# Four cross-attention layers with expert routing and gated feed-forward networks

A Trainium2 kernel in raw Bass, and a series of changes to it. Each change is traced through the code, then its result is given.

The kernel keeps the activations of 32 batches in `core.x` in SBUF and runs four layers over them, each with cross-attention, normalisation, routing for the first three layers, and a feed-forward network of experts. Each phase is an `nc.Block()` in which each queue it uses, of Sync, Vector, Scalar and Tensor, has its own instruction stream, and the setup block also uses the Pool queue for constants. Matmul results pass through PSUM tensors such as `core.bankA`, `core.bankS`, `core.bankT` and `core.bankO`, which Vector and Scalar read out into SBUF. Within a block, a hand-over between engines is a counted semaphore: the producing instruction carries `then_inc`, and the consumer waits for a value, which in loops is derived from the batch or trip index. Semaphores are cleared and released by `give_back` between layers, and the final block stores `core.x` to `out`.

## The inputs

The reference program's inputs, by name, type and shape:

~~~text
x: float32 [32, 128, 128]
ctx_1024: float32 [32, 128, 128]
mask_BxS2_ff1: float32 [32, 128]
mask_Bx1xS2_bf1: bool [32, 1, 128]
mask_1x1xSxS2_ff0: float32 [1, 1, 128, 128]
mask_BxS2_ik0: int32 [32, 128]
g_xattn: float32 [4]
g_ffn: float32 [4]
L0_xattn_Wq: float32 [128, 128]
L0_xattn_bq: float32 [128]
L0_xattn_Wk: float32 [128, 128]
L0_xattn_bk: float32 [128]
L0_xattn_Wv: float32 [128, 128]
L0_xattn_bv: float32 [128]
L0_xattn_Wo: float32 [128, 128]
L0_xattn_bo: float32 [128]
L0_ffn_Wg: float32 [8, 128]
L0_ffn_bg: float32 [8]
L0_ffn_bias: float32 [8]
L0_ffn_W1: float32 [8, 512, 128]
L0_ffn_b1: float32 [8, 512]
L0_ffn_W2: float32 [8, 128, 512]
L0_ffn_b2: float32 [8, 128]
L0_ffn_Ws1: float32 [512, 128]
L0_ffn_bs1: float32 [512]
L0_ffn_Ws2: float32 [128, 512]
L0_ffn_bs2: float32 [128]
L1_xattn_wq: float32 [128, 128]
L1_xattn_wk: float32 [128, 128]
L1_xattn_wv: float32 [128, 128]
L1_xattn_ln_gamma: float32 [128]
L1_xattn_ln_beta: float32 [128]
L1_xattn_dense_w: float32 [128, 128]
L1_xattn_dense_b: float32 [128]
L1_ffn_Wr: float32 [128, 8]
L1_ffn_br: float32 [8]
L1_ffn_W1: float32 [8, 128, 256]
L1_ffn_b1: float32 [8, 256]
L1_ffn_W2: float32 [8, 256, 128]
L1_ffn_b2: float32 [8, 128]
L2_xattn_Wq: float32 [128, 128]
L2_xattn_bq: float32 [128]
L2_xattn_Wk: float32 [128, 128]
L2_xattn_bk: float32 [128]
L2_xattn_Wv: float32 [128, 128]
L2_xattn_bv: float32 [128]
L2_xattn_Wo: float32 [128, 128]
L2_xattn_bo: float32 [128]
L2_ffn_router_w: float32 [8, 128]
L2_ffn_w1: float32 [8, 128, 512]
L2_ffn_b1: float32 [8, 512]
L2_ffn_w2: float32 [8, 512, 128]
L2_ffn_b2: float32 [8, 128]
L3_xattn_Wq: float32 [128, 128]
L3_xattn_bq: float32 [128]
L3_xattn_Wk: float32 [128, 128]
L3_xattn_bk: float32 [128]
L3_xattn_Wv: float32 [128, 128]
L3_xattn_bv: float32 [128]
L3_xattn_Wo: float32 [128, 128]
L3_xattn_bo: float32 [128]
L3_ffn_w1: float32 [128, 512]
L3_ffn_b1: float32 [512]
L3_ffn_w2: float32 [512, 128]
L3_ffn_b2: float32 [128]
~~~

## The kernel

This version passes the check below. Parts that the changes do not touch are left out, as marked.

~~~python
import numpy as np
import concourse.bass as bass
from concourse import mybir
from contextlib import ExitStack
F32 = mybir.dt.float32
I32 = mybir.dt.int32
U8 = mybir.dt.uint8
ALU = mybir.AluOpType
ACT = mybir.ActivationFunctionType
AX = mybir.AxisListType.X
P = 128
D = 128
NB = 32
HEADS = 16
HD = D // HEADS
GROUPS = 4
PER = HEADS // GROUPS
E = 8
BLOCK = 4
NBLK = NB // BLOCK
CAPACITY = 768
EPS = 1e-5
EPS_LN1 = 1e-6
EPS_K = 1e-6
NEG = 1e9
class Batch:
    def __init__(self, i, c):
        self.i, self.c = i, c
        self.n = i * 2 + c if not isinstance(i, int) else 2 * i + c
        self.slot = c % 2
        self.turn = i + c // 2
    def shift(self, k):
        return Batch(self.i, self.c + k)
def wait(eng, sem, value):
    if isinstance(value, int) and value <= 0:
        return
    eng.wait_ge(sem, value)
def pipelined(eng, step):
    step(Batch(0, -1), False, False, True)
    step(Batch(0, 0), False, True, True)
    step(Batch(0, 1), True, True, True)
    step(Batch(0, 2), True, True, True)
    with eng.Fori(0, (NB - 4) // 2) as i:
        for u in (0, 1):
            step(Batch(i, 3 + u), True, True, True)
    step(Batch(0, NB - 1), True, True, False)
    step(Batch(0, NB), True, False, False)
def tile_of(t, n, w=D):
    if isinstance(n, int):
        return t[:, n * w:(n + 1) * w]
    return t[:, bass.ds(n * w, w)]
def moments(nc, dve, chain, base, stats, mean, var, total, gap):
    s = stats.rearrange("p (n c) -> p n c", c=6)
    nc.vector.tensor_tensor(mean, s[:, :, 1], s[:, :, 4], ALU.add)
    nc.vector.tensor_tensor(gap, s[:, :, 1], s[:, :, 4], ALU.subtract)
    nc.vector.tensor_tensor(total, s[:, :, 2], s[:, :, 5], ALU.add).then_inc(chain, 1)
    dve.wait_ge(chain, base + 1)
    nc.vector.tensor_scalar(mean, mean, 0.5, None, ALU.mult)
    nc.vector.scalar_tensor_tensor(out=gap, in0=gap, scalar=0.25, in1=gap, op0=ALU.mult, op1=ALU.mult).then_inc(chain, 1)
    dve.wait_ge(chain, base + 2)
    nc.vector.scalar_tensor_tensor(out=var, in0=total, scalar=1.0 / D, in1=gap, op0=ALU.mult, op1=ALU.add).then_inc(chain, 1)
    dve.wait_ge(chain, base + 3)
def rebuild_norm_scale(nc, sem, core, eps):
    chain, ready, root = sem("chain"), sem("var_ready"), sem("root_ready")
    done = sem("rstd_ready")
    with nc.Block() as block:
        @block.vector
        def _(dve):
            moments(nc, dve, chain, 0, core.stats[:], core.mean[:], core.var[:], core.half_sum[:], core.half_gap[:])
            nc.vector.tensor_scalar(core.rstd[:], core.var[:], eps, None, ALU.add).then_inc(ready, 1)
            dve.wait_ge(root, 1)
            nc.vector.reciprocal(core.rstd[:], core.root[:]).then_inc(done, 1)
            dve.wait_ge(done, 1)
        @block.scalar
        def _(act):
            act.wait_ge(ready, 1)
            nc.scalar.activation(core.root[:], core.rstd[:], ACT.Sqrt).then_inc(root, 1)
def softmax_attention(nc, sem, core, w, masked, src):
    ctx_in = [sem("ctx_in0"), sem("ctx_in1")]
# ... lines 80 to 89 left out
    A, S, T, O = core.bankA, core.bankS, core.bankT, core.bankO
    q_norm = float(HD) ** -0.5
    with nc.Block() as block:
        @block.sync
        def _(sp):
            def load(b):
                wait(sp, proj, b.n - 1)
                sp.dma_start(core.ctxT[b.slot][:], core.ctxT_dram[bass.ds(b.n, 1) if not isinstance(b.n, int) else slice(b.n, b.n + 1)]
                             .rearrange("o d t -> d (o t)")).then_inc(ctx_in[b.slot], 16)
            load(Batch(0, 0))
            load(Batch(0, 1))
            with sp.Fori(0, (NB - 2) // 2) as i:
                for u in (0, 1):
                    load(Batch(i, 2 + u))
        @block.vector
        def _(dve):
            def step(b, back, middle, front):
# ... lines 107 to 117 left out
                if middle:
                    for hf in range(2):
# ... lines 120 to 129 left out
                        nc.vector.tensor_reduce(out=m, in_=source.rearrange("p (h k) -> p h k", k=P), op=ALU.max,
                                                axis=AX).then_inc(top, 1)
                        wait(dve, top, b.n * 2 + hf + 1)
                        nc.vector.tensor_tensor(half.rearrange("p (h k) -> p h k", k=P), source.rearrange("p (h k) -> p h k", k=P),
                                                m.rearrange("p (h o) -> p h o", o=1).to_broadcast([P, 8, P]), ALU.subtract).then_inc(shifted, 1)
# ... lines 135 to 175 left out
        def _(act):
            def step(b, back, middle, front):
                n, c = b.shift(1), b.shift(-1)
                if back:
                    for g in range(GROUPS):
                        wait(act, turned, c.n * 4 + g + 1)
                        wait(act, mixed, c.n * 4 + g - 1)
                        nc.scalar.activation(core.probsT[g % 2][:], T[g % 2][:], ACT.Copy).then_inc(probs_out, 1)
                if front:
                    wait(act, xnT_ready, n.n + 1)
                    nc.scalar.activation(core.xnT1[:], A[:, 0:128], ACT.Copy).then_inc(xnT_out, 1)
                if back:
                    wait(act, oT_ready, c.n + 1)
                    nc.scalar.activation(core.oT[:], O[:, 256:384], ACT.Copy).then_inc(oT_out, 1)
                if middle:
                    for hf in range(2):
                        wait(act, shifted, b.n * 2 + hf + 1)
                        half = core.probs[b.slot][:, hf * 1024:(hf + 1) * 1024]
                        nc.scalar.activation(half, half, ACT.Exp).then_inc(expd, 1)
                if front:
                    wait(act, v_out, n.n + 1)
                    wait(act, scores, n.n * 2)
                    for g in range(GROUPS):
                        r = slice(32 * g, 32 * g + 32)
                        nc.scalar.activation(core.qz[r, g * P:(g + 1) * P], A[r, 128:256], ACT.Identity,
                                             bias=w.bq[r, 0:1], scale=q_norm).then_inc(q_out, 1)
            pipelined(act, step)
        @block.tensor
        def _(pe):
            def step(b, back, middle, front):
# ... lines 206 to 215 left out
                def turn(g):
                    wait(pe, expd, c.n * 2 + g // 2 + 1)
                    wait(pe, probs_out, c.n * 4 + g - 1)
                    for s in range(PER):
                        h = g * PER + s
                        last = nc.tensor.transpose(T[g % 2][:, s * P:(s + 1) * P], core.probs[c.slot][:, h * P:(h + 1) * P], core.ident[:])
                    last.then_inc(turned, 1)
                def mix(g):
                    wait(pe, probs_out, c.n * 4 + g + 1)
                    for s in range(PER):
                        h = g * PER + s
                        last = nc.tensor.matmul(O[:, h * 9:h * 9 + 9], core.probsT[g % 2][:, s * P:(s + 1) * P],
                                                core.v[c.slot][:, h * 9:h * 9 + 9], start=True, stop=True)
                    last.then_inc(mixed, 1)
# ... lines 230 to 233 left out
                if front:
                    wait(pe, q_out, n.n * 4)
                    wait(pe, v_out, n.n)
                    wait(pe, xn_ready, n.n + 1)
                    nc.tensor.transpose(A[:, 0:128], core.xn[n.slot][:], core.ident[:]).then_inc(xnT_ready, 1)
                if back:
                    wait(pe, normed, c.n + 1)
                    nc.tensor.transpose(O[:, 256:384], core.o[:], core.ident[:]).then_inc(oT_ready, 1)
                if front:
# ... lines 243 to 245 left out
                    nc.tensor.matmul(A[:, 256:384], w.wk[:], core.ctxT[n.slot][:], start=True, stop=True)
                    nc.tensor.matmul(A[:, 384:512], core.ctxT[n.slot][:], w.wv[:], start=True, stop=True).then_inc(proj, 1)
                if back:
                    wait(pe, oT_out, c.n + 1)
                    nc.tensor.matmul(O[:, 384:512], core.oT[:], w.wo[:], start=True, stop=True).then_inc(y_ready, 1)
            pipelined(pe, step)
def linear_attention(nc, sem, core, w):
# ... lines 253 to 256 left out
    S, T, A, O = core.bankS, core.bankT, core.bankA, core.bankO
    B4 = BLOCK
    where = [S[0][:, 0:512], S[0][:, 512:1024], S[1][:, 0:512]]
    L = core.lin
    STEPS = 25
    with nc.Block() as block:
        @block.sync
        def _(sp):
            with sp.Fori(0, NB // B4) as r:
                wait(sp, proj, r)
                sp.dma_start(L.ctxT[:].rearrange("d (b t) -> d b t", b=B4),
                             core.ctxT_dram[bass.ds(r * B4, B4)].rearrange("b d t -> d b t")).then_inc(ctx_in, 16)
        @block.vector
        def _(dve):
            with dve.Fori(0, NB // B4) as r:
                done = [0]
                def link(ins):
                    done[0] += 1
                    ins.then_inc(chain, 1)
                    dve.wait_ge(chain, r * STEPS + done[0])
                for j in range(B4):
                    n = r * B4 + j
# ... lines 279 to 288 left out
                done[0] += 3
                nc.vector.tensor_scalar(L.var[:, 0:12], L.var[:, 0:12], EPS_LN1, None, ALU.add).then_inc(var_ready, 1)
                dve.wait_ge(root_ready, r * 2 + 1)
                link(nc.vector.reciprocal(L.rs[:, 0:12], L.root[:, 0:12]))
# ... lines 293 to 347 left out
                done[0] += 3
                nc.vector.tensor_scalar(L.var[:, 0:B4], L.var[:, 0:B4], EPS_LN1, None, ALU.add).then_inc(var_ready, 1)
                dve.wait_ge(root_ready, r * 2 + 2)
                link(nc.vector.reciprocal(L.rs[:, 0:B4], L.root[:, 0:B4]))
# ... lines 352 to 365 left out
        def _(act):
            with act.Fori(0, NB // B4) as r:
                act.wait_ge(xnT_ready, r + 1)
                nc.scalar.activation(L.xnT[:], A[:, 0:512], ACT.Copy).then_inc(xnT_out, 1)
                act.wait_ge(var_ready, r * 2 + 1)
                nc.scalar.activation(L.root[:, 0:12], L.var[:, 0:12], ACT.Sqrt).then_inc(root_ready, 1)
                act.wait_ge(qT_ready, r + 1)
                nc.scalar.activation(L.qT[:], S[1][:, 512:1024], ACT.Copy).then_inc(qT_out, 1)
                act.wait_ge(attT_ready, r + 1)
                nc.scalar.activation(L.attT[:], A[:, 0:512], ACT.Copy).then_inc(attT_out, 1)
                act.wait_ge(var_ready, r * 2 + 2)
                nc.scalar.activation(L.root[:, 0:B4], L.var[:, 0:B4], ACT.Sqrt).then_inc(root_ready, 1)
        @block.tensor
        def _(pe):
# ... lines 380 to 412 left out
def norm_and_route(nc, sem, core, w):
    xn_ready, xnT_ready, xnT_out, logit_ready, logit_out = (sem("xn_ready"), sem("xnT_ready"), sem("xnT_out"), sem("logit_ready"), sem("logit_out"))
    T, A = core.bankT, [core.bankA, core.bankO]
    routed = w.router is not None
    per = 2 if routed else 1
    with nc.Block() as block:
        @block.vector
        def _(dve):
            with dve.Fori(0, NB // 2) as i:
                for u in (0, 1):
                    n = Batch(i, u)
                    wait(dve, xnT_ready, n.n - 1) if u else wait(dve, xnT_ready, n.i * 2)
                    nc.vector.tensor_scalar(core.xn[u][:], tile_of(core.x, n.n), tile_of(core.mean, n.n, 1),
                                            tile_of(core.rstd, n.n, 1), ALU.subtract, ALU.mult).then_inc(xn_ready, 1)
                if routed:
                    for u in (0, 1):
                        n = Batch(i, u)
                        dve.wait_ge(logit_ready, n.n + 1)
                        nc.vector.tensor_tensor(tile_of(core.logits, n.n, E), A[u][:, 0:E], w.router_bias[:], ALU.add).then_inc(logit_out, 1)
        @block.scalar
        def _(act):
            with act.Fori(0, NB // 2) as i:
                for u in (0, 1):
                    n = Batch(i, u)
                    act.wait_ge(xnT_ready, n.n + 1)
                    if routed:
                        act.wait_ge(logit_ready, i * 2)
                        nc.scalar.activation(core.xnTs[u][:], T[u][:, 0:P], ACT.Copy).then_inc(xnT_out, 1)
                    nc.scalar.activation(tile_of(core.xnT, n.n), T[u][:, 0:P], ACT.Copy).then_inc(xnT_out, 1)
        @block.tensor
        def _(pe):
            with pe.Fori(0, NB // 2) as i:
                for u in (0, 1):
                    n = Batch(i, u)
                    pe.wait_ge(xn_ready, n.n + 1)
                    pe.wait_ge(xnT_out, i * (2 * per))
                    nc.tensor.transpose(T[u][:, 0:P], core.xn[u][:], core.ident[:]).then_inc(xnT_ready, 1)
                if routed:
                    for u in (0, 1):
                        n = Batch(i, u)
                        pe.wait_ge(xnT_out, n.n * 2 + 1)
                        pe.wait_ge(logit_out, i * 2)
                        nc.tensor.matmul(A[u][:, 0:E], core.xnTs[u][:], w.router[:], start=True, stop=True).then_inc(logit_ready, 1)
def route(nc, sem, core, kind, gate):
    chain, act_in, act_out, rank_in, rank_ready = sem("chain"), sem("act_in"), sem("act_out"), sem("rank_in"), sem("rank_ready")
    R = core.route
    N = NB * E
    v3 = lambda a: a[:].rearrange("p (n e) -> p n e", e=E)
    row = lambda a: a[:].rearrange("p (n o) -> p n o", o=1).to_broadcast([P, NB, E])
    tg = core.gate[:, gate:gate + 1]
    with nc.Block() as block:
        @block.vector
        def _(dve):
            done = [0]
            def link(ins):
                done[0] += 1
                ins.then_inc(chain, 1)
                dve.wait_ge(chain, done[0])
            def first_of_largest(out, values, top, mark, best):
                link(nc.vector.tensor_reduce(out=top[:], in_=v3(values), op=ALU.max, axis=AX))
                link(nc.vector.tensor_tensor(v3(mark), v3(values), row(top), ALU.is_equal))
                link(nc.vector.tensor_tensor(mark[:], mark[:], core.countdown[:], ALU.mult))
                link(nc.vector.tensor_reduce(out=best[:], in_=v3(mark), op=ALU.max, axis=AX))
                link(nc.vector.tensor_tensor(v3(out), v3(mark), row(best), ALU.is_equal))
            if kind == "top2":
                dve.wait_ge(act_out, 1)
                first_of_largest(R.one, R.prob, R.top, R.mark, R.best)
                link(nc.vector.tensor_scalar(R.left[:], R.one[:], -1.0, 1.0, ALU.mult, ALU.add))
                link(nc.vector.tensor_tensor(R.left[:], R.prob[:], R.left[:], ALU.mult))
                link(nc.vector.tensor_tensor(R.left[:], R.left[:], R.one[:], ALU.subtract))
                first_of_largest(R.two, R.left, R.top, R.mark, R.best)
                link(nc.vector.tensor_tensor(R.one[:], R.one[:], R.two[:], ALU.add))
                link(nc.vector.tensor_tensor(R.one[:], R.one[:], R.prob[:], ALU.mult))
            else:
                link(nc.vector.tensor_reduce(out=R.top[:], in_=v3(core.logits), op=ALU.max, axis=AX))
                nc.vector.tensor_tensor(v3(R.left), v3(core.logits), row(R.top), ALU.subtract).then_inc(act_in, 1)
                dve.wait_ge(act_out, 1)
                link(nc.vector.tensor_reduce(out=R.best[:], in_=v3(R.prob), op=ALU.add, axis=AX))
                link(nc.vector.reciprocal(R.top[:], R.best[:]))
                link(nc.vector.tensor_tensor(v3(R.prob), v3(R.prob), row(R.top), ALU.mult))
                first_of_largest(R.one, R.prob, R.top, R.mark, R.best)
                if kind == "capacity":
                    nc.vector.engine_nop().then_inc(rank_in, 1)
                    dve.wait_ge(rank_ready, 1)
                    link(nc.vector.memset(R.two[:], 0.0))
                    link(nc.vector.tensor_copy(R.two[:, E:N], core.bankT[1][:, 0:N - E]))
                    a, b = R.two, R.mark
                    for shift in (1, 2, 4, 8, 16):
                        k = shift * E
                        nc.vector.tensor_copy(b[:, 0:k], a[:, 0:k]).then_inc(chain, 1)
                        done[0] += 1
                        link(nc.vector.tensor_tensor(b[:, k:N], a[:, k:N], a[:, 0:N - k], ALU.add))
                        a, b = b, a
                    link(nc.vector.tensor_tensor(a[:], a[:], core.bankT[0][:, 0:N], ALU.add))
                    link(nc.vector.tensor_scalar(a[:], a[:], float(CAPACITY), None, ALU.is_le))
                    link(nc.vector.tensor_tensor(R.one[:], R.one[:], a[:], ALU.mult))
                link(nc.vector.tensor_tensor(R.one[:], R.one[:], R.prob[:], ALU.mult))
            link(nc.vector.tensor_scalar(core.weight[:], R.one[:], tg, None, ALU.mult))
        @block.scalar
        def _(act):
            if kind == "top2":
                nc.scalar.activation(R.prob[:], core.logits[:], ACT.Sigmoid).then_inc(act_out, 1)
            else:
                act.wait_ge(act_in, 1)
                nc.scalar.activation(R.prob[:], R.left[:], ACT.Exp).then_inc(act_out, 1)
        @block.tensor
        def _(pe):
            if kind == "capacity":
                pe.wait_ge(rank_in, 1)
                nc.tensor.matmul(core.bankT[0][:, 0:N], core.upper[:], R.one[:], start=True, stop=True)
                nc.tensor.matmul(core.bankT[1][:, 0:N], core.ones[:], R.one[:], start=True, stop=True).then_inc(rank_ready, 1)
def feed_forward(nc, sem, core, w):
    hidden, hidden_out, y_ready, y_read, added, stats_new = (
        sem("hidden"), sem("hidden_out"), sem("y_ready"), sem("y_read"), sem("added"), sem("stats_new"))
    C, X = w.chunks, w.experts
    H = core.bankS
    Y = core.bankT
    W = BLOCK * P
    tiles_at = BLOCK // C if C < BLOCK else 1
    def steps():
        return range(2 * X)
    with nc.Block() as block:
        @block.tensor
        def _(pe):
            with pe.Fori(0, NBLK // 2) as i:
                for j in range(2 * X + 1):
                    e, half = j % X, j // X
                    for c in range(C):
                        if j < 2 * X:
                            k = j * C + c
                            if k >= 2:
                                pe.wait_ge(hidden_out, i * (2 * X * C) + k - 1)
                            else:
                                pe.wait_ge(hidden_out, i * (2 * X * C))
                            nc.tensor.matmul(H[k % 2][:, 0:W], w.w1[:, (e * C + c) * P:(e * C + c + 1) * P],
                                             core.xnT[:, bass.ds(i * (2 * W) + half * W, W)], start=True, stop=True).then_inc(hidden, 1)
                        if j >= 1:
                            t = j - 1
                            f = t % X
                            if c == 0:
                                pe.wait_ge(hidden_out, i * (2 * X * C) + (t + 1) * C)
                                if t >= 2:
                                    pe.wait_ge(y_read, i * (2 * X) + t - 1)
                                else:
                                    pe.wait_ge(y_read, i * (2 * X))
                            for q in range(c * tiles_at, (c + 1) * tiles_at):
                                for cc in range(C):
                                    last = nc.tensor.matmul(Y[t % 2][:, q * D:(q + 1) * D], core.hidden[t % 2][:, cc * W + q * P:cc * W + (q + 1) * P],
                                                            w.w2[:, (f * C + cc) * D:(f * C + cc + 1) * D], start=(cc == 0), stop=(cc == C - 1))
                            if c == C - 1:
                                last.then_inc(y_ready, 1)
        @block.scalar
        def _(act):
            with act.Fori(0, NBLK // 2) as i:
                for j in steps():
                    e = j % X
                    if j >= 2:
                        act.wait_ge(y_ready, i * (2 * X) + j - 1)
                    else:
                        act.wait_ge(y_ready, i * (2 * X))
                    for c in range(C):
                        k = j * C + c
                        act.wait_ge(hidden, i * (2 * X * C) + k + 1)
                        nc.scalar.activation(core.hidden[j % 2][:, c * W:(c + 1) * W], H[k % 2][:, 0:W], w.act,
                                             bias=w.b1[:, e * C + c:e * C + c + 1]).then_inc(hidden_out, 1)
        @block.vector
        def _(dve):
            with dve.Fori(0, NBLK // 2) as i:
                for j in steps():
                    e, half = j % X, j // X
                    dve.wait_ge(y_ready, i * (2 * X) + j + 1)
                    tiles = [i * (2 * BLOCK) + half * BLOCK + q for q in range(BLOCK)]
                    def weight(q):
                        if e >= w.routed:
                            return core.gate[:, w.gate:w.gate + 1]
                        return core.weight[:, bass.ds(tiles[q] * E + e, 1)]
                    if j:
                        dve.wait_ge(added, i * (2 * X) + j)
                    for q in range(BLOCK):
                        xt = tile_of(core.x, tiles[q])
                        last = nc.vector.scalar_tensor_tensor(out=xt, in0=Y[j % 2][:, q * D:(q + 1) * D], scalar=weight(q), in1=xt,
                                                              op0=ALU.mult, op1=ALU.add)
                    last.then_inc(y_read, 1)
                    dve.wait_ge(y_read, i * (2 * X) + j + 1)
                    for q in range(BLOCK):
                        xt = tile_of(core.x, tiles[q])
                        last = nc.vector.scalar_tensor_tensor(out=xt, in0=w.b2[:, e * D:(e + 1) * D], scalar=weight(q), in1=xt,
                                                              op0=ALU.mult, op1=ALU.add)
                    last.then_inc(added, 1)
                    if e == X - 1:
                        dve.wait_ge(added, i * (2 * X) + j + 1)
                        nc.vector.memset(core.pause[:], 0.0)
                        for q in range(BLOCK):
                            last = nc.vector.bn_stats(tile_of(core.stats, tiles[q], 6), tile_of(core.x, tiles[q]))
                        last.then_inc(stats_new, 1)
            dve.wait_ge(stats_new, NBLK)
class Named:
    pass
def program(nc, a, out):
    ctx = ExitStack()
    with ctx:
        phase = [""]
        def sb(name, cols, dt=F32):
            return ctx.enter_context(nc.sbuf_tensor(name, [P, cols], dt))
        taken = []
        def sem(name):
            taken.append(nc.alloc_semaphore(name=f"{phase[0]}_{name}"))
            return taken[-1]
        def give_back():
            with nc.Block() as block:
                @block.sync
                def _(sp):
                    for s in taken:
                        sp.sem_clear(s)
            for s in taken:
                nc.release_semaphore(s)
            taken.clear()
        core = Named()
        core.ctxT_dram = a["ctxT"]
        core.bankA = ctx.enter_context(nc.psum_tensor("bankA", [P, 512], F32))
        core.bankS = [ctx.enter_context(nc.psum_tensor(f"bankS{h}", [P, 1024], F32)) for h in range(2)]
        core.bankT = [ctx.enter_context(nc.psum_tensor(f"bankT{h}", [P, 512], F32)) for h in range(2)]
        core.bankO = ctx.enter_context(nc.psum_tensor("bankO", [P, 512], F32))
        core.x = sb("x", NB * D)
        core.xnT = sb("xnT", NB * P)
        core.key_on = sb("key_on", NB * P)
        core.key_neg = sb("key_neg", NB * P)
        core.stats, core.rstd, core.root = sb("stats", NB * 6), sb("rstd", NB), sb("root", NB)
        core.mean, core.var, core.half_sum, core.half_gap, core.pause = sb("mean", NB), sb("var", NB), sb("half_sum", NB), sb("half_gap", NB), sb("pause", 1)
        core.gate = sb("gate", 8)
        core.ident, core.ones, core.upper = sb("ident", P), sb("ones", P), sb("upper", P)
        core.head_of4, core.own_block, core.own_head = sb("head_of4", PER * P), sb("own_block", D), sb("own_head", HEADS)
        core.perm, core.even16 = sb("perm", P), sb("even16", 2)
        core.countdown = sb("countdown", NB * E)
        core.ctxT = [sb(f"ctxT{s}", P) for s in range(2)]
        core.xn = [sb(f"xn{s}", D) for s in range(2)]
        core.xnT1, core.bias, core.top, core.recip = sb("xnT1", P), sb("bias", P), sb("top", HEADS), sb("recip", HEADS)
        core.xnTs = [sb(f"xnTs{s}", P) for s in range(2)]
        core.k, core.kz, core.qz = sb("k", P), sb("kz", PER * P), sb("qz", GROUPS * P)
        core.v = [sb(f"v{s}", HEADS * (HD + 1)) for s in range(2)]
        core.o, core.oT, core.y = sb("o", D), sb("oT", P), sb("y", D)
        big = sb("big", 2 * HEADS * P + 2 * PER * P)
        core.probs = [big[:, s * HEADS * P:(s + 1) * HEADS * P] for s in range(2)]
        core.probsT = [big[:, 2 * HEADS * P + s * PER * P:2 * HEADS * P + (s + 1) * PER * P] for s in range(2)]
        core.hidden = core.probs
        L = core.lin = Named()
        at = 0
        for name, cols in (("xn", 512), ("xnT", 512), ("qkv", 1536), ("vx", 4 * 129), ("kvm", 4 * 144), ("qT", 512)):
            setattr_named(L, name, big[:, at:at + cols])
            at += cols
        lin = sb("lin", 3 * 512 + 72 + 36 + 12 + 12 + 12 + 64 + 64)
        at = 0
        for name, cols in (("ctxT", 512), ("attT", 512), ("y", 512), ("stat6", 72), ("mean", 12), ("total", 12), ("gap", 12), ("var", 12), ("root", 12), ("rs", 12), ("z", 64), ("zr", 64)):
            setattr_named(L, name, lin[:, at:at + cols])
            at += cols
        L.twice, L.turned, L.part, L.att = core.key_on[:, 0:1024], core.key_on[:, 1024:2048], core.key_on[:, 2048:2560], core.key_on[:, 2560:3072]
        core.logits, core.weight = sb("logits", NB * E), sb("weight", NB * E)
        R = core.route = Named()
        for name, cols in (("prob", NB * E), ("one", NB * E), ("two", NB * E), ("mark", NB * E), ("left", NB * E), ("top", NB), ("best", NB)):
            setattr_named(R, name, sb("route_" + name, cols))
        w1_big = sb("w1_big", 9 * 4 * P)
        w2_big = sb("w2_big", 9 * 4 * D)
        b2_big = sb("b2_big", 9 * D)
        phase[0] = "setup"
        loaded, const0, const1, const2, gate_done = sem("loaded"), sem("const0"), sem("const1"), sem("const2"), sem("gate_done")
        first, chain, own1 = sem("first"), sem("chain"), sem("own1")
        W = {}
        loads = []
        def weight_tile(name, cols, src):
            t = sb(name, cols)
            loads.append((t[:], src))
            return t
        for l in (0, 2, 3):
            w = W[l] = Named()
            w.gate = l
            w.wq, w.wk, w.wv, w.wo = (weight_tile(f"w{k}{l}", D, a[f"w{k}{l}"]) for k in "qkvo")
            w.bq, w.bk = (weight_tile(f"b{k}{l}", 1, a[f"b{k}{l}"].rearrange("(p o) -> p o", o=1)) for k in "qk")
            w.bv, w.bo = (weight_tile(f"b{k}{l}", D, a[f"b{k}{l}"].partition_broadcast(P)) for k in "vo")
        w = W[1] = Named()
        w.gate = 1
        w.wq, w.wk, w.wv, w.wd = (weight_tile(f"w{k}1", D, a[f"w{k}1"]) for k in "qkvd")
        w.gamma, w.beta, w.bd = (weight_tile(n, D, a[n].partition_broadcast(P)) for n in ("gamma", "beta", "bd1"))
        w.em = weight_tile("em", NB, a["em"])
        src = weight_tile("src", P, a["src"])
        ffn = {}
        for l, X, C, router, act in ((0, 9, 4, "wr0", ACT.Gelu), (1, 8, 2, "wr1", ACT.Relu), (2, 8, 4, "wr2", ACT.Gelu), (3, 1, 4, None, ACT.Gelu)):
            f = ffn[l] = Named()
# ... lines 700 to 702 left out
            f.router = weight_tile(router, E, a[router]) if router else None
            f.router_bias = sb(f"router_bias{l}", E)
        extra = sb("extra_bias", E)
        loads.append((ffn[0].router_bias[:], a["bg0"].partition_broadcast(P)))
        loads.append((extra[:], a["bias0"].partition_broadcast(P)))
# ... lines 708 to 711 left out
        with nc.Block() as block:
            @block.sync
            def _(sp):
                for dst, s in loads:
                    sp.dma_start(dst, s).then_inc(loaded, 16)
                sp.wait_ge(loaded, 16 * len(loads))
            @block.gpsimd
            def _(pool):
                pool.memset(core.ones[:], 1.0)
                pool.memset(core.ident[:], 0.0)
                pool.memset(core.qz[:], 0.0)
                pool.memset(core.perm[:], 0.0)
                pool.memset(core.v[0][:], 1.0)
                pool.memset(core.v[1][:], 1.0)
                pool.memset(core.head_of4[:], 1.0)
                pool.memset(core.own_block[:], 1.0)
                pool.memset(core.own_head[:], 1.0)
                pool.iota(core.countdown[:], pattern=[[0, NB], [-1, E]], base=E, channel_multiplier=0,
                          allow_small_or_imprecise_dtypes=True).then_inc(const0, 1)
                pool.wait_ge(const0, 1)
                pool.affine_select(out=core.ident[:], in_=core.ident[:], compare_op=ALU.not_equal, fill=1.0, base=0,
                                   pattern=[[-1, P]], channel_multiplier=1).then_inc(const1, 1)
                pv = core.perm[:].rearrange("p (h a) -> p h a", h=HEADS)
                pool.affine_select(out=pv, in_=pv, compare_op=ALU.not_equal, fill=1.0, base=0,
                                   pattern=[[-1, HEADS], [-HEADS, P // HEADS]], channel_multiplier=1).then_inc(const1, 1)
                pool.affine_select(out=core.upper[:], in_=core.ones[:], compare_op=ALU.is_ge, fill=0.0, base=0,
                                   pattern=[[1, P]], channel_multiplier=-1).then_inc(const1, 1)
                for t, pat in ((core.own_head[:], [[-HD, HEADS]]), (core.own_block[:].rearrange("p (h c) -> p h c", c=HD), [[-HD, HEADS], [0, HD]])):
                    pool.affine_select(out=t, in_=t, compare_op=ALU.is_ge, fill=0.0, base=0, pattern=pat,
                                       channel_multiplier=1).then_inc(const1, 1)
                pool.wait_ge(const1, 5)
                for t, pat in ((core.own_head[:], [[HD, HEADS]]), (core.own_block[:].rearrange("p (h c) -> p h c", c=HD), [[HD, HEADS], [0, HD]])):
                    pool.affine_select(out=t, in_=t, compare_op=ALU.is_ge, fill=0.0, base=HD - 1, pattern=pat,
                                       channel_multiplier=-1).then_inc(const2, 1)
            @block.vector
            def _(dve):
                dve.wait_ge(const2, 2)
                hs = core.own_head[:].rearrange("p (g s) -> p s g", s=PER)
                nc.vector.tensor_reduce(out=core.top[:, 0:PER], in_=hs, op=ALU.max, axis=AX).then_inc(chain, 1)
                nc.vector.tensor_reduce(out=core.even16[:], in_=core.own_head[:].rearrange("p (q r s) -> p r q s", r=2, s=2), op=ALU.max,
                                        axis=mybir.AxisListType.XY).then_inc(chain, 1)
                dve.wait_ge(chain, 1)
                nc.vector.tensor_tensor(core.head_of4[:].rearrange("p (s k) -> p s k", k=P), core.head_of4[:].rearrange("p (s k) -> p s k", k=P),
                                        core.top[:, 0:PER].rearrange("p (s o) -> p s o", o=1).to_broadcast([P, PER, P]), ALU.mult).then_inc(chain, 1)
                dve.wait_ge(loaded, 16 * len(loads))
                nc.vector.tensor_tensor(ffn[0].router_bias[:], ffn[0].router_bias[:], extra[:], ALU.add).then_inc(chain, 1)
                nc.vector.memset(ffn[2].router_bias[:], 0.0).then_inc(chain, 1)
                for l in (0, 2, 3):
                    nc.vector.tensor_scalar(W[l].bq[:], W[l].bq[:], float(HD) ** -0.5, None, ALU.mult).then_inc(chain, 1)
                with dve.Fori(0, NB) as n:
                    nc.vector.bn_stats(tile_of(core.stats, n, 6), tile_of(core.x, n)).then_inc(first, 1)
                dve.wait_ge(first, NB)
                dve.wait_ge(chain, 8)
            @block.scalar
            def _(act):
                act.wait_ge(loaded, 16 * len(loads))
                nc.scalar.activation(core.gate[:], core.gate[:], ACT.Tanh).then_inc(gate_done, 1)
        def load_weights(l):
            f = ffn[l]
            phase[0] = f"load{l}"
            landed = sem("landed")
            parts = [(w1_big[:, 0:f.experts * f.chunks * P], a[f"w1_{l}"]),
                     (w2_big[:, 0:f.experts * f.chunks * D], a[f"w2_{l}"]),
                     (b2_big[:, 0:f.experts * D], a[f"b2_{l}"].partition_broadcast(P))]
            with nc.Block() as block:
                @block.sync
                def _(sp):
                    for dst, s in parts:
                        sp.dma_start(dst, s).then_inc(landed, 16)
                    sp.wait_ge(landed, 16 * len(parts))
        def load_mask(l):
            phase[0] = f"mask{l}"
            landed, on, neg = sem("landed"), sem("on"), sem("neg")
            raw = core.xnT[:].bitcast(I32) if l == 3 else core.xnT[:, 0:NB * P // 4].bitcast(U8)
            with nc.Block() as block:
                @block.sync
                def _(sp):
                    sp.dma_start(raw, a[f"mask{l}"].partition_broadcast(P)).then_inc(landed, 16)
                @block.vector
                def _(dve):
                    dve.wait_ge(landed, 16)
                    nc.vector.tensor_scalar(core.key_on[:], raw, 0.0, None, ALU.not_equal).then_inc(on, 1)
                    dve.wait_ge(on, 1)
                    nc.vector.tensor_scalar(core.key_neg[:], core.key_on[:], -1.0, NEG, ALU.add, ALU.mult).then_inc(neg, 1)
                    dve.wait_ge(neg, 1)
        for l in range(4):
# ... lines 798 to 800 left out
            if l == 1:
                phase[0] = "lin1"
                linear_attention_setup(nc, sem, core)
                linear_attention(nc, sem, core, W[1])
                phase[0] = "v1"
            else:
                if l >= 2:
                    load_mask(l)
                phase[0] = f"att{l}"
                softmax_attention(nc, sem, core, W[l], l >= 2, src if l == 3 else None)
            phase[0] = f"norm{l}f"
            rebuild_norm_scale(nc, sem, core, EPS)
            phase[0] = f"xnT{l}"
            norm_and_route(nc, sem, core, ffn[l])
            if l < 3:
                phase[0] = f"route{l}"
                route(nc, sem, core, ("top2", "top1", "capacity")[l], 4 + l)
            phase[0] = f"ffn{l}"
            feed_forward(nc, sem, core, ffn[l])
            give_back()
        phase[0] = "store"
        stored = sem("stored")
        with nc.Block() as block:
            @block.sync
            def _(sp):
                sp.dma_start(out.rearrange("n p d -> p n d"), core.x[:].rearrange("p (n d) -> p n d", d=D)).then_inc(stored, 16)
                sp.wait_ge(stored, 16)
def setattr_named(obj, name, value):
    obj.__dict__[name] = value
def linear_attention_setup(nc, sem, core):
    done = sem("ones_column")
    with nc.Block() as block:
        @block.vector
        def _(dve):
            nc.vector.memset(core.lin.vx[:], 1.0).then_inc(done, 1)
            dve.wait_ge(done, 1)
def laid_out(inputs):
    v = {k: np.asarray(x) for k, x in inputs.items()}
    g = {}
    g["x"] = v["x"]
    g["ctxT"] = v["ctx_1024"].transpose(0, 2, 1)
    for l in (0, 2, 3):
        for k in "qkvo":
            m = v[f"L{l}_xattn_W{k}"]
            g[f"w{k}{l}"] = m if l == 2 else m.T
            g[f"b{k}{l}"] = v[f"L{l}_xattn_b{k}"]
    g["wq1"], g["wk1"], g["wv1"], g["wd1"] = v["L1_xattn_wq"], v["L1_xattn_wk"], v["L1_xattn_wv"], v["L1_xattn_dense_w"]
    g["gamma"], g["beta"], g["bd1"] = v["L1_xattn_ln_gamma"], v["L1_xattn_ln_beta"], v["L1_xattn_dense_b"]
    g["em"] = v["mask_BxS2_ff1"].T
    g["src"] = v["mask_1x1xSxS2_ff0"].reshape(P, P)
    g["mask2"] = v["mask_Bx1xS2_bf1"].view(np.uint8).reshape(-1)
    g["mask3"] = v["mask_BxS2_ik0"].reshape(-1)
    g["g_xattn"], g["g_ffn"] = v["g_xattn"], v["g_ffn"]
    def first(m):
        return m.transpose(1, 0, 2).reshape(D, -1)
    def second(m):
        e, h, d = m.shape
        return m.reshape(e, h // P, P, d).transpose(2, 0, 1, 3).reshape(P, -1)
    def bias(m):
        e, h = m.shape
        return m.reshape(e, h // P, P).transpose(2, 0, 1).reshape(P, -1)
    g["w1_0"] = first(np.concatenate([v["L0_ffn_W1"], v["L0_ffn_Ws1"][None]]).transpose(0, 2, 1))
    g["w2_0"] = second(np.concatenate([v["L0_ffn_W2"], v["L0_ffn_Ws2"][None]]).transpose(0, 2, 1))
    g["b1_0"] = bias(np.concatenate([v["L0_ffn_b1"], v["L0_ffn_bs1"][None]]))
    g["b2_0"] = np.concatenate([v["L0_ffn_b2"], v["L0_ffn_bs2"][None]]).reshape(-1)
    g["wr0"], g["bg0"], g["bias0"] = v["L0_ffn_Wg"].T, v["L0_ffn_bg"], v["L0_ffn_bias"]
    g["w1_1"], g["w2_1"], g["b1_1"], g["b2_1"] = first(v["L1_ffn_W1"]), second(v["L1_ffn_W2"]), bias(v["L1_ffn_b1"]), v["L1_ffn_b2"].reshape(-1)
    g["wr1"], g["br1"] = v["L1_ffn_Wr"], v["L1_ffn_br"]
    g["w1_2"], g["w2_2"], g["b1_2"], g["b2_2"] = first(v["L2_ffn_w1"]), second(v["L2_ffn_w2"]), bias(v["L2_ffn_b1"]), v["L2_ffn_b2"].reshape(-1)
    g["wr2"] = v["L2_ffn_router_w"].T
    g["w1_3"], g["w2_3"] = v["L3_ffn_w1"], second(v["L3_ffn_w2"][None])
    g["b1_3"], g["b2_3"] = bias(v["L3_ffn_b1"][None]), v["L3_ffn_b2"]
    return g
def kernel(**inputs):
    import concourse.bacc as _bacc
    from concourse.bass_utils import run_bass_kernel_spmd as _run
    g = laid_out(inputs)
    nc = _bacc.Bacc("TRN2", target_bir_lowering=False, num_devices=1)
    arrays, args = {}, {}
    for name, m in g.items():
        m = np.ascontiguousarray(m)
        arrays[f"in_{name}"] = m
        args[name] = nc.dram_tensor(f"in_{name}", m.shape, mybir.dt.from_np(m.dtype), kind="ExternalInput").ap()
    out = nc.dram_tensor("out_x", (NB, P, D), F32, kind="ExternalOutput").ap()
    program(nc, args, out)
    r = _run(nc, [arrays], core_ids=[0])
    return r.results[0]["out_x"]
~~~

## The check

Each version is built for the chip and then run in the instruction-level simulator with its race detector on. The run must end, and the outputs must be finite and agree with the reference within bounds. A version can fail by a data race (a PSUM bank conflict among them), a semaphore race, a deadlock, NaN or inf, wrong values, a read of memory that it has not written, or a refusal by the build. The simulator fills memory that was never written with NaN and refuses most reads of bytes that still belong to an earlier tile.

## Change 1, to the kernel above

~~~diff
--- before.py
+++ after.py
@@ -761,7 +761,7 @@
                 with dve.Fori(0, NB) as n:
                     nc.vector.bn_stats(tile_of(core.stats, n, 6), tile_of(core.x, n)).then_inc(first, 1)
                 dve.wait_ge(first, NB)
-                dve.wait_ge(chain, 8)
+                dve.wait_ge(chain, 7)
             @block.scalar
             def _(act):
                 act.wait_ge(loaded, 16 * len(loads))
@@ -834,7 +834,9 @@
         def _(dve):
             nc.vector.memset(core.lin.vx[:], 1.0).then_inc(done, 1)
             dve.wait_ge(done, 1)
-def laid_out(inputs):
+def kernel(**inputs):
+    import concourse.bacc as _bacc
+    from concourse.bass_utils import run_bass_kernel_spmd as _run
     v = {k: np.asarray(x) for k, x in inputs.items()}
     g = {}
     g["x"] = v["x"]
@@ -870,11 +872,6 @@
     g["wr2"] = v["L2_ffn_router_w"].T
     g["w1_3"], g["w2_3"] = v["L3_ffn_w1"], second(v["L3_ffn_w2"][None])
     g["b1_3"], g["b2_3"] = bias(v["L3_ffn_b1"][None]), v["L3_ffn_b2"]
-    return g
-def kernel(**inputs):
-    import concourse.bacc as _bacc
-    from concourse.bass_utils import run_bass_kernel_spmd as _run
-    g = laid_out(inputs)
     nc = _bacc.Bacc("TRN2", target_bir_lowering=False, num_devices=1)
     arrays, args = {}, {}
     for name, m in g.items():
~~~

The change lowers the Vector queue's last setup wait on `chain` from 8 to 7 and folds the body of `laid_out` into `kernel`. Two things are to be checked: whether the waits that end the setup block cover every Vector write that increments `chain`, the scaling of `W[3].bq` included, and whether `kernel` still builds every entry of `g` before it makes `arrays` and `args`.

Eight Vector instructions of the setup block raise `chain`: the reduces into `core.top` and `core.even16`, the product into `core.head_of4`, the sum into `ffn[0].router_bias`, the memset of `ffn[2].router_bias`, and three scalings of `bq`. At 7, the wait alone leaves the last, on `W[3].bq`, uncounted.

Just before it stands `dve.wait_ge(first, NB)`, which needs all 32 `bn_stats` complete, and each is queued behind that scaling. The Trainium skill's PSUM page calls VectorE's queue strict FIFO, and its VectorE page finds a stale read of a Vector result gone once one Vector operation intervenes. Here 32 do. Vector therefore leaves the block with all eight writes done, and layer 3's `bias=w.bq[r, 0:1]` reads the scaled value.

In `kernel`, `v` is built from the keyword dictionary `inputs`, and `first`, `second` and `bias` are defined before their calls. Every `g[...]` line precedes `nc = _bacc.Bacc(...)`. `g` is now built in `kernel` itself, so `return g` and the call are not needed, and `g.items()` yields the same entries.

Verdict: it passes the check.

Result: the version passed the check.

## Change 2, on top of change 1

~~~diff
--- before.py
+++ after.py
@@ -656,20 +656,15 @@
         core.probsT = [big[:, 2 * HEADS * P + s * PER * P:2 * HEADS * P + (s + 1) * PER * P] for s in range(2)]
         core.hidden = core.probs
         L = core.lin = Named()
-        at = 0
-        for name, cols in (("xn", 512), ("xnT", 512), ("qkv", 1536), ("vx", 4 * 129), ("kvm", 4 * 144), ("qT", 512)):
-            setattr_named(L, name, big[:, at:at + cols])
-            at += cols
+        L.xn, L.xnT, L.qkv, L.vx, L.kvm, L.qT = cut(big, (512, 512, 1536, 4 * 129, 4 * 144, 512))
         lin = sb("lin", 3 * 512 + 72 + 36 + 12 + 12 + 12 + 64 + 64)
-        at = 0
-        for name, cols in (("ctxT", 512), ("attT", 512), ("y", 512), ("stat6", 72), ("mean", 12), ("total", 12), ("gap", 12), ("var", 12), ("root", 12), ("rs", 12), ("z", 64), ("zr", 64)):
-            setattr_named(L, name, lin[:, at:at + cols])
-            at += cols
+        L.ctxT, L.attT, L.y, L.stat6, L.mean, L.total, L.gap, L.var, L.root, L.rs, L.z, L.zr = cut(
+            lin, (512, 512, 512, 72, 12, 12, 12, 12, 12, 12, 64, 64))
         L.twice, L.turned, L.part, L.att = core.key_on[:, 0:1024], core.key_on[:, 1024:2048], core.key_on[:, 2048:2560], core.key_on[:, 2560:3072]
         core.logits, core.weight = sb("logits", NB * E), sb("weight", NB * E)
         R = core.route = Named()
-        for name, cols in (("prob", NB * E), ("one", NB * E), ("two", NB * E), ("mark", NB * E), ("left", NB * E), ("top", NB), ("best", NB)):
-            setattr_named(R, name, sb("route_" + name, cols))
+        R.prob, R.one, R.two, R.mark, R.left = (sb("route_" + name, NB * E) for name in ("prob", "one", "two", "mark", "left"))
+        R.top, R.best = sb("route_top", NB), sb("route_best", NB)
         w1_big = sb("w1_big", 9 * 4 * P)
         w2_big = sb("w2_big", 9 * 4 * D)
         b2_big = sb("b2_big", 9 * D)
@@ -761,7 +756,7 @@
                 with dve.Fori(0, NB) as n:
                     nc.vector.bn_stats(tile_of(core.stats, n, 6), tile_of(core.x, n)).then_inc(first, 1)
                 dve.wait_ge(first, NB)
-                dve.wait_ge(chain, 7)
+                dve.wait_ge(chain, 8)
             @block.scalar
             def _(act):
                 act.wait_ge(loaded, 16 * len(loads))
@@ -825,8 +820,9 @@
             def _(sp):
                 sp.dma_start(out.rearrange("n p d -> p n d"), core.x[:].rearrange("p (n d) -> p n d", d=D)).then_inc(stored, 16)
                 sp.wait_ge(stored, 16)
-def setattr_named(obj, name, value):
-    obj.__dict__[name] = value
+def cut(buffer, widths):
+    ends = [sum(widths[:k + 1]) for k in range(len(widths))]
+    return [buffer[:, end - width:end] for end, width in zip(ends, widths)]
 def linear_attention_setup(nc, sem, core):
     done = sem("ones_column")
     with nc.Block() as block:
~~~

The change replaces the `setattr_named` loops with a `cut` helper and explicit assignments for `L` and `R`, and raises the last setup wait on `chain` from 7 to 8. Two things are to be checked: whether `cut` gives each view of `big` and `lin` the columns the running offset `at` gave it, and whether the setup block's Vector instructions increment `chain` eight times.

`cut` sets `ends` to the running sums of `widths` and slices `buffer[:, end - width:end]`. For `big` this gives `L.xn` 0 to 512, `L.xnT` to 1024, `L.qkv` to 2560, `L.vx` to 3076, `L.kvm` to 3652 and `L.qT` to 4164, inside 5120 columns. For `lin`, three views of 512 end at 1536, `L.stat6` at 1608, six views of 12 at 1680, and `L.z` and `L.zr` at 1744 and 1808, the full width of `lin`. The old `at` gave each name the same start and end. Six and twelve names meet six and twelve widths. `R` gets five buffers of `NB * E` columns and two of `NB`, as the loop gave.

On `chain`, the reduces into `core.top` and `core.even16` make 2, `core.head_of4` 3, the two `router_bias` writes 5, and the `bq` scalings for `l in (0, 2, 3)` 8. All precede `dve.wait_ge(chain, 8)` in Vector's own stream, and none waits for a later instruction. The count reaches 8 and the wait passes.

Verdict: it passes the check.

Result: the version passed the check.

## Change 3, on top of change 2

~~~diff
--- before.py
+++ after.py
@@ -743,8 +743,6 @@
                 dve.wait_ge(const2, 2)
                 hs = core.own_head[:].rearrange("p (g s) -> p s g", s=PER)
                 nc.vector.tensor_reduce(out=core.top[:, 0:PER], in_=hs, op=ALU.max, axis=AX).then_inc(chain, 1)
-                nc.vector.tensor_reduce(out=core.even16[:], in_=core.own_head[:].rearrange("p (q r s) -> p r q s", r=2, s=2), op=ALU.max,
-                                        axis=mybir.AxisListType.XY).then_inc(chain, 1)
                 dve.wait_ge(chain, 1)
                 nc.vector.tensor_tensor(core.head_of4[:].rearrange("p (s k) -> p s k", k=P), core.head_of4[:].rearrange("p (s k) -> p s k", k=P),
                                         core.top[:, 0:PER].rearrange("p (s o) -> p s o", o=1).to_broadcast([P, PER, P]), ALU.mult).then_inc(chain, 1)
@@ -830,9 +828,7 @@
         def _(dve):
             nc.vector.memset(core.lin.vx[:], 1.0).then_inc(done, 1)
             dve.wait_ge(done, 1)
-def kernel(**inputs):
-    import concourse.bacc as _bacc
-    from concourse.bass_utils import run_bass_kernel_spmd as _run
+def laid_out(inputs):
     v = {k: np.asarray(x) for k, x in inputs.items()}
     g = {}
     g["x"] = v["x"]
@@ -868,6 +864,11 @@
     g["wr2"] = v["L2_ffn_router_w"].T
     g["w1_3"], g["w2_3"] = v["L3_ffn_w1"], second(v["L3_ffn_w2"][None])
     g["b1_3"], g["b2_3"] = bias(v["L3_ffn_b1"][None]), v["L3_ffn_b2"]
+    return g
+def kernel(**inputs):
+    import concourse.bacc as _bacc
+    from concourse.bass_utils import run_bass_kernel_spmd as _run
+    g = laid_out(inputs)
     nc = _bacc.Bacc("TRN2", target_bir_lowering=False, num_devices=1)
     arrays, args = {}, {}
     for name, m in g.items():
~~~

The change removes the setup `tensor_reduce` that writes `core.even16` and increments `chain`, and moves input preparation from `kernel` into `laid_out`. Two things are to be checked: whether the remaining Vector instructions of the setup block raise `chain` to the 8 that `dve.wait_ge(chain, 8)` asks for, and whether no later instruction reads `core.even16` without another write to it.

`chain` starts the setup block at 0, and each `then_inc(chain, 1)` adds one. The reduce into `core.top` makes 1, which satisfies `dve.wait_ge(chain, 1)`. The product into `core.head_of4` makes 2, the sum into `ffn[0].router_bias` 3, the memset of `ffn[2].router_bias` 4, and the scalings of `bq` for `l in (0, 2, 3)` make 5, 6 and 7. The `bn_stats` loop raises `first`, not `chain`; after 32 trips `dve.wait_ge(first, NB)` passes.

Vector then meets `dve.wait_ge(chain, 8)` with the count at 7. Sync raises `loaded`, Pool raises `const0`, `const1` and `const2`, and Scalar raises `gate_done`. The eighth increment would have to come from Vector, whose stream is parked on this wait. Vector never leaves the block, and the other engines finish their parts without being able to free it.

`core.even16` has lost its setup write, but any later reader of it lies beyond this block. The missing increment is met first, and the run cannot end.

Verdict: it deadlocks.

Result: the version deadlocked.

~~~text
DeadlockException: Deadlock detected!
simulate(): machine quiescent with 5 timeline(s) still parked — deadlock:
  The program has branches, so an instruction said to be still to come may never run.
  Core 0: DVE is stuck at I-164 (UnconditionalBranch): setup_chain (Sem106) is 7 and must be >= 8. Everything found on this core that adds to it has run; DVE I-135 (TensorScalarPtr, kernel.py:753) is the last in program order.
  Core 0: PE is stuck at I-169 (EventSemaphore): barrier_Pool_Activation_PE_DVE_SP_release (Sem97) is 0 and must be >= 1. PL I-176 (EventSemaphore) would add 4, but comes 1 instruction after I-175, where PL is stuck; 35 more instructions would add to it.
[cut]
~~~
